# A change to a kernel

A Trainium2 kernel in raw Bass for eight cores. Each change is traced through the code before it is run; then its result is given, and at the end why.

## The inputs

The reference program's inputs, by name, type and shape, before any split over the cores:

~~~text
x: float32 [1, 96, 512, 512]
L0_conv_qkv_w: float32 [288, 96]
L0_conv_qkv_b: float32 [288]
L0_conv_dw_w: float32 [288, 1, 3, 3]
L0_conv_dw_b: float32 [288]
L0_conv_proj_w: float32 [96, 96]
L0_conv_proj_b: float32 [96]
L0_conv_temperature: float32 [6, 1, 1]
L0_conv_rel_bias_table: float32 [225, 6]
L0_ffn_W1: float32 [384, 96]
L0_ffn_b1: float32 [384]
L0_ffn_W2: float32 [96, 384]
L0_ffn_b2: float32 [96]
~~~

## The kernel

This version passes the check below. Parts that the changes do not touch are left out, as marked.

~~~python
import concourse.bass as bass
from concourse import mybir
from contextlib import ExitStack
FP32, FP16, FP8 = mybir.dt.float32, mybir.dt.float16, mybir.dt.float8e5
ALU, ACT, AX = mybir.AluOpType, mybir.ActivationFunctionType, mybir.AxisListType
CORES = 8
WS = 8
NP = WS * WS
NW = 8
PX = NW * NP
NQ = PX // 128
STEPS = (0, -1, 1)
XB = 4
CB = 2
OB = 2
def qkv_row_order(C, PC):
    rows = [range(0, C), range(2 * C, 2 * C + PC), range(C, 2 * C), range(2 * C + PC, 2 * C + 2 * PC),
            range(2 * C + 2 * PC, 3 * C)]
    return [i for r in rows for i in r]
def metaformer_block_kernel(nc, x_chan, x_pix, conv_rows, dw_taps, matrices, rel_table, out):
    N, C = x_chan.shape[0], x_chan.shape[1]
    HEADS = rel_table.shape[0]
    HD = C // HEADS
    PAIRS = HEADS // 2
    PC = 2 * HD
    KA = C + 1
    CONV = 3 * C
    WIDE = 2 * 128
    DY = 3 * CONV
    E = 128 - C
    KR = 3 * E + 6
    MT = (matrices.shape[1] - 128 - NW // 2 * PC - 7 - NP - C) // (1 + 128 + C)
    HID = MT * 128
    SIDE = 2 * WS - 1
    REL_RUN = (WS - 1) * SIDE + WS
    TILE_M = [C + PC, C + PC, PC]
    ctx = ExitStack()
    with ctx:
        ctx.enter_context(nc.allow_non_contiguous_dma(reason="small weights and the bias table"))
        def sb(name, shape, dt=FP32):
            return ctx.enter_context(nc.sbuf_tensor(name, shape, dt))
        def sem(name):
            return ctx.enter_context(nc.semaphore(name))
        mats = sb("mats", [128, matrices.shape[1]])
        at = 0
        def part(rows, cols):
            nonlocal at
            at += cols
            return mats[0:rows, at - cols:at]
# ... lines 50 to 55 left out
        w2_f = part(128, MT * C)
        eps = sb("eps", [128, 2, NQ])
        rows = sb("rows", [128, 3, C + 11])
        dw_all = sb("dw_all", [KA, 3, DY])
# ... lines 60 to 83 left out
        xc = sb("xc", [C, CB, PX])
        xp = sb("xp", [128, XB, NQ, C])
        ln_st, ln_mv = sb("ln_st", [128, 2, NQ, 6]), sb("ln_mv", [128, 2, NQ, 2])
        ln_var, ln_log, ln_y, ln_ta, ln_tb, ln_r, ln_nb = (
            sb(f"ln_{n}", [128, 2, NQ]) for n in ("var", "log", "y", "ta", "tb", "r", "nb"))
        xn = [sb(f"xn{i}", [128, NQ, C]) for i in (1, 2)]
        x1_pix = sb("x1_pix", [128, NQ, C])
        xa = sb("xa", [128, 2, PX], FP16)
        xb = sb("xb", [128, 2, PX], FP16)
# ... lines 93 to 130 left out
        fb16 = sb("fb16", [C, PX], FP16)
        o_sb = sb("o_sb", [C, OB, PX])
        conv_ps = [ctx.enter_context(nc.psum_tensor(f"conv_ps{j}", [128, PX], FP32)) for j in range(3)]
        turn_ps = ctx.enter_context(nc.psum_tensor("turn_ps", [128, 2, 512], FP32))
        wide_ps = ctx.enter_context(nc.psum_tensor("wide_ps", [128, 3, 512], FP32))
# ... lines 136 to 142 left out
        s_xp = [sem(f"s_xp{i}") for i in range(XB)]
        s_o = [sem(f"s_o{i}") for i in range(OB)]
        s_thirds = [sem(f"s_thirds{i}") for i in range(2)]
        s_kx = [sem(f"s_kx{i}") for i in range(2)]
        s_v = [sem(f"s_v{i}") for i in range(2)]
        names = ("cva cvb cvc qv kv v2 qsq ksq qss kss qkcl qkln qky qkta qktb qkr qn kn "
                 "tq tk qT kT sp p_sp z_sp rz_sp gps g_ch gm_ch gs_ch "
                 "e_ch z_ch rz_ch a_ch aT_ch vps vn ups u0 u1 attps att_sb yps x1 x2ps x2q hps h16 hb16 hq fps f16 "
                 "fb16 out xps1 xh_hi xh_lo xT2 xs2").split()
        names += "st1 st2 mv1 mv2 lnvar lnlog lny lnta lntb lnr lnnb xn1 xn2".split()
        done = {n: sem("s_" + n) for n in names}
        def after(eng, name, unit, per=1):
            if 0 <= unit < N:
                eng.wait_ge(done[name], (unit + 1) * per)
        def after_latest(eng, *steps):
            for step in steps:
                if 0 <= step[1] < N:
                    return after(eng, *step)
        def live(unit):
            return 0 <= unit < N
        LAG = 5
        def after_set(eng, name, u):
            eng.wait_ge(done[name], u + 1)
        def sides(u):
            return slice(0 if live(u) else 1, 2 if live(u - LAG) else 1)
        PARTS = [STEPS[i] + 1 for i in range(3)]
        UPPER_MOVES = 2
        MOVES = 8
        BIAS_MOVES = 3
        THIRDS = 5
        PARTED = HEADS
        def parted(eng, unit):
            if 0 <= unit < N:
                eng.wait_ge(s_kx[unit % 2], 16 * PARTED * (unit // 2 + 1))
        V_PARTS = 2 + NW // 2
        def gathered(eng, unit):
            if 0 <= unit < N:
                eng.wait_ge(s_v[unit % 2], 16 * V_PARTS * (unit // 2 + 1))
        ROW = WS * 2
        def by_pair(ap):
            return ap.rearrange("p (i r m) -> p i r m", r=WS, m=ROW)
        def unpaired(ap):
            return ap.rearrange("p (i n h) -> p i h n", n=NP, h=2)
        def both_heads():
            return wide_ps[0:C, 0:2, :].rearrange("p h (i a n) -> p (h i) a n", a=2, n=NP)
        def by_half(ap):
            return ap.rearrange("p (i h n) -> p i h n", n=NP, h=2)
        def per_window(ap):
            return ap.rearrange("p (w n) -> p w n", n=NP)
        SLOTS = range(-5, N - 3)
        LAST_SLOTS = range(N - 3, N + 2)
        def units(t):
            return t + 5, t + 4, t + 3, t + 2, t + 1, t, t - 1
        def last_units(t):
            return *units(t)[3:], (t - 2 if t > LAST_SLOTS[0] else -1)
        FILLS = 6
        PREPS = 6
        TURNS = 6
        block = ctx.enter_context(nc.Block())
        @block.sync
        def _(sp):
            def load_pix(u):
                if live(u):
                    after(sp, "xn1", u - XB, NQ)
                    sp.dma_start(xp[:, u % XB, :, :], x_pix[u]).then_inc(s_xp[u % XB], 16)
            def load_chan(u):
                if live(u):
                    after(sp, "x1", u - CB)
                    sp.dma_start(xc[:, u % CB, :], x_chan[u]).then_inc(s_xc[u % CB], 16)
            def part_heads(n):
                after(sp, "kn", n)
                after(sp, "sp", n - 2, PAIRS)
                for h in range(HEADS):
                    rows_h = slice(h * HD, (h + 1) * HD)
                    sp.dma_start(kx[rows_h, n % 2, :, h % 2, :], per_window(kn[rows_h, :])).then_inc(s_kx[n % 2], 16)
            def gather_v(n):
                after(sp, "qv", n)
                after(sp, "v2", n)
                after(sp, "kv", n)
                after(sp, "vps", n - 2)
                side = n % 2
                sp.dma_start(v_sb[0:PC, side, :], qv_sb[C:C + PC, side, :]).then_inc(s_v[side], 16)
                for i in range(NW // 2):
                    sp.dma_start(v_sb[2 * PC:C, side, i * 2 * NP:(i + 1) * 2 * NP],
                                 v2_sb[i * PC:(i + 1) * PC, side, :]).then_inc(s_v[side], 16)
                sp.dma_start(v_sb[PC:2 * PC, side, :], kv_sb[C:C + PC, side, :]).then_inc(s_v[side], 16)
            def move_thirds(a):
                after(sp, "xh_hi", a)
                side = a % 2
                sp.dma_start(xa[C:128, side, :], xa[E:2 * E, side, :]).then_inc(s_thirds[side], 16)
                sp.dma_start(xb[C:128, side, :], xa[0:E, side, :]).then_inc(s_thirds[side], 16)
                for dy in STEPS:
                    r0, r1 = max(0, -dy), WS - max(0, dy)
                    sp.dma_start(by_pair(xr[(dy + 1) * E:(dy + 2) * E, side, :])[:, :, r0:r1, :],
                                 by_pair(xa[2 * E:C, side, :])[:, :, r0 + dy:r1 + dy, :]).then_inc(s_thirds[side], 16)
            sp.dma_start(rows[:, :, :], conv_rows).then_inc(s_rows, 16)
            load_pix(0)
            sp.dma_start(dw_all[:, :, :].rearrange("p k o -> p (k o)"),
                         bass.AP(dw_taps.tensor, 0, [[0, KA], [1, 3 * DY]])).then_inc(s_taps, 16)
            load_pix(1)
            for half in range(2):
                for rn in range(WS):
                    p0 = half * NP + rn * WS
                    sp.dma_start(
                        rel_rows[p0:p0 + WS, :, 0:REL_RUN],
                        bass.AP(rel_table.tensor, rn * SIDE,
                                [[1, WS], [SIDE * SIDE, HEADS], [1, REL_RUN]])).then_inc(s_rel, 16)
            for u in range(2, XB):
                load_pix(u)
            sp.wait_ge(s_hi, 3)
            for dst in (conv_a, conv_b):
                sp.dma_start(dst[0:C, :, :], fold_hi[0:C, :, :]).then_inc(s_upper, 16)
            for dy in range(3):
                sp.dma_start(conv_r[3 * E + dy:3 * E + dy + 1, :], fold_hi[C:KA, dy, :]).then_inc(s_w, 16)
            sp.wait_ge(s_lo, 3)
            sp.dma_start(conv_b[C:128, :, :], fold_lo[0:E, :, :]).then_inc(s_w, 16)
            sp.dma_start(conv_a[C:128, :, :], fold_lo[E:2 * E, :, :]).then_inc(s_w, 16)
            for dy in range(3):
                sp.dma_start(conv_r[dy * E:(dy + 1) * E, :], fold_lo[2 * E:C, dy, :]).then_inc(s_w, 16)
            sp.wait_ge(s_fill, FILLS)
            for t in SLOTS:
                b, a, c, n, s, m, g = units(t)
                if live(n):
                    gather_v(n)
                    part_heads(n)
                if live(a):
                    move_thirds(a)
                load_chan(m + CB)
                if live(g):
                    after(sp, "out", g)
                    sp.dma_start(out[g], o_sb[:, g % OB, :]).then_inc(s_o[g % OB], 16)
                if a >= 0:
                    load_pix(a + XB)
            for t in LAST_SLOTS:
                n, s, m, g, f = last_units(t)
                if live(n):
                    gather_v(n)
                    part_heads(n)
                load_chan(m + CB)
                if live(f):
                    after(sp, "out", f)
                    sp.dma_start(out[f], o_sb[:, f % OB, :]).then_inc(s_o[f % OB], 16)
            for b in range(OB):
                sp.wait_ge(s_o[b], 16 * (N // OB))
        @block.scalar
        def _(act):
            act.dma_start(mats[:, :], matrices).then_inc(s_mats, 16)
            nc.scalar.preload_act_table_set("natural_log_exp_and_others")
            def guess(u):
                i = sides(u)
                after_set(act, "lnvar", u)
                nc.scalar.activation(ln_log[:, i, :], ln_var[:, i, :], ACT.Ln).then_inc(done["lnlog"], 1)
                after_set(act, "lnlog", u)
                nc.scalar.activation(ln_y[:, i, :], ln_log[:, i, :], ACT.Exp, scale=-0.5).then_inc(done["lny"], 1)
            act.wait_ge(s_turned, TURNS)
            nc.scalar.activation(wT[:, :], turn_ps[0:KA, 0, 0:CONV], ACT.Copy).then_inc(s_wT, 1)
            act.wait_ge(s_fill, FILLS)
            guess(0)
            for i, dy in enumerate(PARTS):
                act.wait_ge(s_fold, i + 1)
                nc.scalar.activation(fold_hi[:, dy, :], folded[:, dy, :], ACT.Copy).then_inc(s_hi, 1)
            def evacuate(u, j, dst, name, sq_name, sum_name):
                gathered(act, u - 2)
                nc.scalar.activation(by_half(dst[:, u % 2, :]), unpaired(conv_ps[j][:, :]), ACT.Copy,
                                     scale=unscale[:, j:j + 1]).then_inc(done[name], 1)
                after(act, sum_name, u - 1)
                nc.scalar.activation(qk_sq[:, j, :], conv_ps[j][0:C, :], ACT.Square,
                                     scale=unscale[0:C, j:j + 1]).then_inc(done[sq_name], 1)
            def evacuate_v2(c):
                after(act, "cvc", c)
                gathered(act, c - 2)
                nc.scalar.activation(v2_sb[:, c % 2, :].rearrange("p (h n) -> p h n", h=2),
                                     conv_ps[2][:, 0:2 * NP].rearrange("p (n h) -> p h n", h=2), ACT.Copy,
                                     scale=unscale[:, 2:3]).then_inc(done["v2"], 1)
            def spatial_exp(s, r):
                act.wait_ge(done["sp"], s * PAIRS + r + 1)
                nc.scalar.activation(p_sp[:, s % 2, r, :, :, :].rearrange("p w a n -> p (w a n)"), wide_ps[:, r, :],
                                     ACT.Exp).then_inc(done["p_sp"], 1)
            def weighted_v(m):
                after(act, "ups", m)
                nc.scalar.activation(per_window(u_sb), both_heads()[:, :, 0, :], ACT.Copy, scale=row_parity[:, 0:1])\
                   .then_inc(done["u0"], 1)
            def guess_norms(n):
                after(act, "qkcl", n)
                nc.scalar.activation(qk_ln[:, :, :], qk_cl[:, :, :], ACT.Ln).then_inc(done["qkln"], 1)
                after(act, "qkln", n)
                nc.scalar.activation(qk_y[:, :, :], qk_ln[:, :, :], ACT.Exp, scale=-0.5)\
                  .then_inc(done["qky"], 1)
            def spatial_exps(s):
                after(act, "ups", s - 2)
                after(act, "z_sp", s - 2)
                for r in range(PAIRS):
                    spatial_exp(s, r)
            def channel_exp(s):
                after(act, "gs_ch", s)
                nc.scalar.activation(e_ch[:, :, :], gs_ch[:, :, :], ACT.Exp).then_inc(done["e_ch"], 1)
            def attended(m):
                after(act, "attps", m)
                nc.scalar.activation(att_sb[:, :], wide_ps[0:C, 1, :], ACT.Copy).then_inc(done["att_sb"], 1)
            def eight_bits(g, bank):
                after(act, "x2ps", g)
                nc.scalar.activation(x2q[:, :], conv_ps[bank][0:C, :], ACT.Copy, saturate=False)\
                  .then_inc(done["x2q"], 1)
            def hidden_sums(g):
                after(act, "hps", g)
                nc.scalar.activation(h16[:, :, :], wide_ps[:, :, :], ACT.Copy).then_inc(done["h16"], 1)
            def turned_qk(n):
                after(act, "tq", n)
                nc.scalar.activation(qT[:, :, :].rearrange("p a c -> p (a c)"), turn_ps[:, 0, 0:NQ * C],
                                     ACT.Copy).then_inc(done["qT"], 1)
                after(act, "tk", n)
                nc.scalar.activation(kT[:, :, :].rearrange("p a c -> p (a c)"), turn_ps[:, 1, 0:NQ * C],
                                     ACT.Copy).then_inc(done["kT"], 1)
            def hidden_bits(g):
                after(act, "hb16", g, MT)
                nc.scalar.activation(hq[:, :, :], hb16[:, :, :], ACT.Copy, saturate=False)\
                  .then_inc(done["hq"], 1)
            def attended_pixels(m):
                after(act, "xT2", m)
                nc.scalar.activation(x1_pix[:, :, :].rearrange("p j c -> p (j c)"), conv_ps[2][:, 0:NQ * C],
                                     ACT.Copy).then_inc(done["xs2"], 1)
            def network_sums(g, bank):
                after(act, "fps", g)
                after(act, "fb16", g - 1)
                nc.scalar.activation(f16[:, :], bank[0:C, :], ACT.Copy).then_inc(done["f16"], 1)
            for t in SLOTS:
                b, a, c, n, s, m, g = units(t)
                if live(n):
                    after(act, "cvb", n)
                    evacuate(n, 1, kv_sb, "kv", "ksq", "kss")
                if live(c):
                    evacuate_v2(c)
                if live(n):
                    guess_norms(n)
                if live(m):
                    weighted_v(m)
                if live(s):
                    spatial_exps(s)
                if live(s):
                    channel_exp(s)
                if live(a):
                    after(act, "xps1", a)
                    nc.scalar.activation(xa[0:C, a % 2, :], conv_ps[1][0:C, :], ACT.Copy)\
                      .then_inc(done["xh_hi"], 1)
                if a == 0:
                    act.wait_ge(s_lo, 3)
                    for dy in range(3):
                        act.dma_start(conv_r[3 * E + 3 + dy:3 * E + 4 + dy, :], fold_lo[C:KA, dy, :])\
                           .then_inc(s_bias, 16)
                if live(g):
                    eight_bits(g, 2)
                if live(m):
                    attended(m)
                if live(n):
                    turned_qk(n)
                if live(g):
                    hidden_sums(g)
                if live(c):
                    after(act, "cva", c)
                    evacuate(c, 0, qv_sb, "qv", "qsq", "qss")
                if live(m):
                    attended_pixels(m)
                if live(g):
                    hidden_bits(g)
                if live(g):
                    network_sums(g, wide_ps[:, 2, :])
                if b > 0 and (live(b) or live(m)):
                    guess(b)
            for t in LAST_SLOTS:
                n, s, m, g, f = last_units(t)
                if live(n):
                    after(act, "cvb", n)
                    evacuate(n, 1, kv_sb, "kv", "ksq", "kss")
                if live(m):
                    weighted_v(m)
                if live(f):
                    network_sums(f, conv_ps[0])
                if live(n):
                    guess_norms(n)
                if live(s):
                    spatial_exps(s)
                if live(n):
                    turned_qk(n)
                if live(s):
                    channel_exp(s)
                if live(m):
                    attended(m)
                if live(g):
                    eight_bits(g, 1)
                if live(m):
                    attended_pixels(m)
                if live(g):
                    hidden_sums(g)
                if live(m):
                    guess(m + LAG)
                if live(g):
                    hidden_bits(g)
        @block.vector
        def _(dve):
            dve.wait_ge(s_rows, 16)
            for i, cols in enumerate((slice(0, KA), slice(C + 2, C + 11), slice(C + 1, C + 2))):
                last = nc.vector.tensor_reduce(row_max[:, :, i], rows[:, :, cols], AX.X, ALU.max,
                                               apply_absolute_value=True)
            last.then_inc(s_prep, 1)
            dve.wait_ge(s_prep, 1)
            nc.vector.tensor_tensor(row_scale[:, :], row_max[:, :, 0], row_max[:, :, 1], ALU.mult)\
              .then_inc(s_prep, 1)
            dve.wait_ge(s_prep, 2)
            nc.vector.tensor_tensor(row_scale[:, :], row_scale[:, :], row_max[:, :, 2], ALU.add)\
              .then_inc(s_prep, 1)
            dve.wait_ge(s_prep, 3)
# ... lines 454 to 467 left out
            def statistics(i, u, src):
                for j in range(NQ):
                    nc.vector.bn_stats(ln_st[:, i - 1, j, :], src(j)).then_inc(done[f"st{i}"], 1)
                after(dve, f"st{i}", u, NQ)
                for j in range(NQ):
                    nc.vector.bn_aggr(ln_mv[:, i - 1, j, :], ln_st[:, i - 1, j, :]).then_inc(done[f"mv{i}"], 1)
            def variances(u):
                i = sides(u)
                after(dve, "mv1", u, NQ)
                after(dve, "mv2", u - LAG, NQ)
                nc.vector.tensor_tensor(ln_var[:, i, :], ln_mv[:, i, :, 1], eps[:, i, :], ALU.add)\
                  .then_inc(done["lnvar"], 1)
            def refine(u, step):
                i = sides(u)
                if step == 0:
                    after_set(dve, "lny", u)
                    nc.vector.scalar_tensor_tensor(ln_ta[:, i, :], ln_y[:, i, :], -0.5, ln_y[:, i, :],
                                                   ALU.mult, ALU.mult).then_inc(done["lnta"], 1)
                if step == 1:
                    after_set(dve, "lnta", u)
                    nc.vector.tensor_tensor(ln_tb[:, i, :], ln_var[:, i, :], ln_ta[:, i, :], ALU.mult)\
                      .then_inc(done["lntb"], 1)
                if step == 2:
                    after_set(dve, "lntb", u)
                    after(dve, "xn1", u - 1, NQ)
                    after(dve, "xn2", u - 1 - LAG, NQ)
                    nc.vector.scalar_tensor_tensor(ln_r[:, i, :], ln_tb[:, i, :], 1.5, ln_y[:, i, :],
                                                   ALU.add, ALU.mult).then_inc(done["lnr"], 1)
                if step == 3:
                    after_set(dve, "lnr", u)
                    nc.vector.scalar_tensor_tensor(ln_nb[:, i, :], ln_mv[:, i, :, 0], -1.0, ln_r[:, i, :],
                                                   ALU.mult, ALU.mult).then_inc(done["lnnb"], 1)
            def sum_squares(n, half, sq_name, name):
                after(dve, sq_name, n)
                nc.vector.tensor_reduce(qk_ss[:, half, :].rearrange("p (i h) -> p i h", h=2),
                                        unpaired(qk_sq[:, half, :]), AX.X, ALU.add).then_inc(done[name], 1)
            def refine_all(u):
                for step in range(4):
                    refine(u + LAG, step)
            def refine_norms(u, step):
                if step == 0:
                    after(dve, "qky", u)
                    nc.vector.scalar_tensor_tensor(qk_ta[:, :, :], qk_y[:, :, :], -0.5, qk_y[:, :, :],
                                                   ALU.mult, ALU.mult).then_inc(done["qkta"], 1)
                if step == 1:
                    after(dve, "qkta", u)
                    nc.vector.tensor_tensor(qk_tb[:, :, :], qk_ta[:, :, :], qk_cl[:, :, :], ALU.mult)\
                      .then_inc(done["qktb"], 1)
                if step == 2:
                    after(dve, "qktb", u)
                    nc.vector.scalar_tensor_tensor(qk_r[:, :, :], qk_tb[:, :, :], 1.5, qk_y[:, :, :],
                                                   ALU.add, ALU.mult).then_inc(done["qkr"], 1)
            def unit_norm(n, j, dst, src, name):
                nc.vector.tensor_tensor(per_window(dst), per_window(src[0:C, n % 2, :]),
                                        qk_r[:, j, :].unsqueeze(2).to_broadcast([C, NW, NP]),
                                        ALU.mult).then_inc(done[name], 1)
            def fold(i, dy):
                def tiles(ap):
                    return ((ap[:, 0:3 * WIDE], 0, WIDE), (ap[:, 3 * WIDE:DY], WIDE, CONV))
# ... lines 527 to 538 left out
            def lower_half(i, dy):
                dve.wait_ge(s_hi, i + 1)
                nc.vector.tensor_tensor(fold_lo[:, dy, :], folded[:, dy, :], fold_hi[:, dy, :], ALU.subtract)\
                  .then_inc(s_lo, 1)
            def setup_between(b, s):
# ... lines 544 to 586 left out
                if s == 0:
                    dve.wait_ge(s_ffn, 3)
                    dve.wait_ge(s_fill, FILLS)
            def clamp_squares(n):
                after(dve, "kss", n)
                nc.vector.tensor_scalar(qk_cl[:, :, :], qk_ss[:, :, :], 1e-24, None, ALU.max)\
                  .then_inc(done["qkcl"], 1)
            def scale_scores(s):
                after(dve, "gps", s)
                nc.vector.scalar_tensor_tensor(
                    g_ch[:, :, :].rearrange("p (h w) c -> p h (w c)", h=2), turn_ps[0:C, :, 0:NW // 2 * PC],
                    temp_col, head_mask.unsqueeze(1).to_broadcast([C, 2, NW // 2 * PC]),
                    ALU.mult, ALU.add).then_inc(done["g_ch"], 1)
            def channel_max(s):
                after(dve, "g_ch", s)
                nc.vector.tensor_reduce(gm_ch[:, :], g_ch[:, :, :], AX.X, ALU.max).then_inc(done["gm_ch"], 1)
            def norm_q(n):
                after(dve, "sp", n - 2, PAIRS)
                after(dve, "tq", n - 2)
                after(dve, "qkr", n)
                unit_norm(n, 0, qn[:, n % 2, :], qv_sb, "qn")
            def norm_k(n):
                after(dve, "tk", n - 1)
                parted(dve, n - 1)
                unit_norm(n, 1, kn[:, :], kv_sb, "kn")
            def shift_scores(s):
                after(dve, "gm_ch", s)
                nc.vector.tensor_tensor(gs_ch[:, :, :], g_ch[:, :, :],
                                        gm_ch[:, :].unsqueeze(2).to_broadcast([C, NW, PC]),
                                        ALU.subtract).then_inc(done["gs_ch"], 1)
            def channel_sums(s):
                after(dve, "e_ch", s)
                nc.vector.tensor_reduce(z_ch[:, :], e_ch[:, :, :], AX.X, ALU.add).then_inc(done["z_ch"], 1)
            def channel_inverse(s):
                after(dve, "z_ch", s)
                nc.vector.reciprocal(rz_ch[:, :], z_ch[:, :]).then_inc(done["rz_ch"], 1)
            def channel_weights(s):
                after(dve, "rz_ch", s)
                nc.vector.tensor_tensor(a_ch[:, :, :], e_ch[:, :, :],
                                        rz_ch[:, :].unsqueeze(2).to_broadcast([C, NW, PC]),
                                        ALU.mult).then_inc(done["a_ch"], 1)
            def add_input(m):
                after(dve, "yps", m)
                dve.wait_ge(s_xc[m % CB], 16 * (m // CB + 1))
                after(dve, "out", m - 2)
                nc.vector.scalar_tensor_tensor(x1[:, m % 2, :], conv_ps[2][0:C, :], proj_bias,
                                               xc[:, m % CB, :], ALU.add, ALU.add).then_inc(done["x1"], 1)
            def hidden_bias(g):
                after(dve, "h16", g)
                for j in range(MT):
                    nc.vector.tensor_scalar(hb16[:, j, :], h16[:, j, :], b1_f[:, j:j + 1], 0.0,
                                            ALU.add, ALU.max).then_inc(done["hb16"], 1)
            def spatial_sums(s):
                after(dve, "p_sp", s, PAIRS)
                nc.vector.tensor_reduce(z_sp[:, :, :, :].rearrange("p r w a -> p (r w a)"),
                                        p_sp[:, s % 2, :, :, :, :].rearrange("p r w a n -> p (r w a) n"), AX.X, ALU.add)\
                  .then_inc(done["z_sp"], 1)
            def turn_weights(s):
                after(dve, "a_ch", s)
                for r in range(PAIRS):
                    ch = slice(r * PC, (r + 1) * PC)
                    nc.vector.transpose(aT_ch[ch, s % 2, :, ch], a_ch[ch, :, :]).then_inc(done["aT_ch"], 1)
            def spatial_inverse(s):
                after(dve, "z_sp", s)
                nc.vector.reciprocal(rz_sp[:, :, :, :], z_sp[:, :, :, :].rearrange("p r w a -> p w r a"))\
                  .then_inc(done["rz_sp"], 1)
            def statistics_2(m):
                after(dve, "xs2", m)
                statistics(2, m, lambda j: x1_pix[:, j, :])
            def divide_v(s):
                after(dve, "rz_sp", s)
                after(dve, "vps", s)
                nc.vector.tensor_tensor(
                    vn[:, :, :].rearrange("p w (h d) -> p (w h) d", d=HD),
                    turn_ps[:, 0, 0:NQ * C].rearrange("p (h d) -> p h d", d=HD),
                    rz_sp[:, :, :, :].rearrange("p w r a -> p (w r a)").unsqueeze(2)
                    .to_broadcast([128, NW // 2 * HEADS, HD]), ALU.mult).then_inc(done["vn"], 1)
            def second_heads(m):
                after(dve, "u0", m)
                nc.vector.scalar_tensor_tensor(per_window(u_sb), both_heads()[:, :, 1, :], row_parity[:, 1:2],
                                               per_window(u_sb), ALU.mult, ALU.add).then_inc(done["u1"], 1)
            def network_bias(g):
                after(dve, "f16", g)
                after(dve, "out", g - 1)
                nc.vector.tensor_scalar(fb16[:, :], f16[:, :], b2_f[:, 0:1], None, ALU.add)\
                  .then_inc(done["fb16"], 1)
            for t in SLOTS:
                b, a, c, n, s, m, g = units(t)
                if live(n):
                    sum_squares(n, 0, "qsq", "qss")
                    sum_squares(n, 1, "ksq", "kss")
                    clamp_squares(n)
                if a > 0 and (live(a) or live(g)):
                    for step in range(4):
                        refine(a, step)
                if live(n):
                    refine_norms(n, 0)
                    refine_norms(n, 1)
                if live(m):
                    second_heads(m)
                if live(n):
                    refine_norms(n, 2)
                if live(s):
                    scale_scores(s)
                    channel_max(s)
                if live(n):
                    norm_q(n)
                if live(s):
                    shift_scores(s)
                if live(n):
                    norm_k(n)
                if live(b):
                    dve.wait_ge(s_xp[b % XB], 16 * (b // XB + 1))
                    statistics(1, b, lambda j: xp[:, b % XB, j, :])
                if live(s):
                    channel_sums(s)
                    channel_inverse(s)
                if live(a):
                    after(dve, "xh_hi", a)
                    nc.vector.tensor_tensor(xb[0:C, a % 2, :], conv_ps[1][0:C, :], xa[0:C, a % 2, :],
                                            ALU.subtract).then_inc(done["xh_lo"], 1)
                if live(s):
                    channel_weights(s)
                    spatial_sums(s)
                if live(m):
                    add_input(m)
                if live(g):
                    hidden_bias(g)
                if live(s):
                    turn_weights(s)
                setup_between(b, s)
                if live(s):
                    spatial_inverse(s)
                if live(m):
                    statistics_2(m)
                if b > 0 and (live(b) or live(m)):
                    variances(b)
                if live(s):
                    divide_v(s)
                if live(g):
                    network_bias(g)
            for t in LAST_SLOTS:
                n, s, m, g, f = last_units(t)
                if live(n):
                    sum_squares(n, 0, "qsq", "qss")
                if live(n):
                    refine_all(g)
                if live(n):
                    sum_squares(n, 1, "ksq", "kss")
                    clamp_squares(n)
                if live(s):
                    scale_scores(s)
# ... lines 739 to 744 left out
                    channel_max(s)
                if live(n):
                    norm_k(n)
                if live(f):
                    network_bias(f)
                if live(m):
                    second_heads(m)
                if live(s):
                    shift_scores(s)
                    channel_sums(s)
                if live(s):
                    channel_inverse(s)
                    channel_weights(s)
                    spatial_sums(s)
                    turn_weights(s)
                if live(m):
                    add_input(m)
                if live(s):
                    spatial_inverse(s)
                    divide_v(s)
                if live(m):
                    statistics_2(m)
                    variances(m + LAG)
                if live(g):
                    hidden_bias(g)
                if live(m):
                    refine_all(m)
        @block.gpsimd
        def _(pool):
            fills = ((b_scaled[:, :, :], 0.0), (eps[:, 0, :], 1e-6), (eps[:, 1, :], 1e-5),
                     (xr[0:3 * E, :, :], 0.0), (kx[:, :, :, :, :], 0.0), (aT_ch[:, :, :, :], 0.0))
            for i, (dst, value) in enumerate(fills):
                nc.gpsimd.memset(dst, value).then_inc(s_fill, 1)
                pool.wait_ge(s_fill, i + 1)
            def normalise(i, u, src):
                after_set(pool, "lnnb", u if i == 1 else u + LAG)
                for j in range(NQ):
                    nc.gpsimd.tensor_scalar(xn[i - 1][:, j, :], src(j), ln_r[:, i - 1, j:j + 1],
                                            ln_nb[:, i - 1, j:j + 1], ALU.mult, ALU.add).then_inc(done[f"xn{i}"], 1)
            def add_residual(g):
                after(pool, "fb16", g)
                if g >= OB:
                    pool.wait_ge(s_o[g % OB], 16 * (g // OB))
                nc.gpsimd.tensor_tensor(o_sb[:, g % OB, :], x1[:, g % 2, :], fb16[:, :], ALU.add)\
                  .then_inc(done["out"], 1)
            for t in SLOTS:
                b, a, c, n, s, m, g = units(t)
                if live(g):
                    normalise(2, g, lambda j: x1_pix[:, j, :])
                if live(a):
                    after(pool, "xps1", a - 1)
                    normalise(1, a, lambda j: xp[:, a % XB, j, :])
                if live(g):
                    add_residual(g)
            for t in LAST_SLOTS:
                n, s, m, g, f = last_units(t)
                if live(n):
                    normalise(2, g, lambda j: x1_pix[:, j, :])
                if live(f):
                    add_residual(f)
                if live(m):
                    after(pool, "x2ps", g)
                    normalise(2, m, lambda j: x1_pix[:, j, :])
        @block.tensor
        def _(pe):
            mm = nc.tensor.matmul
            pe.wait_ge(s_mats, 16)
            pe.wait_ge(s_prep, PREPS)
            for i, src in enumerate((w_scaled, b_scaled)):
                for j, rows_j in enumerate(TILE_M):
                    o0 = j * TILE_M[0]
                    nc.tensor.transpose(turn_ps[0:KA, i, o0:o0 + rows_j], src[0:rows_j, j, :],
                                        ident[0:rows_j, 0:rows_j]).then_inc(s_turned, 1)
            def conv(c, j, first, last):
                def cols(dx):
                    return slice((dx + 1) * WIDE + j * 128, (dx + 1) * WIDE + (j + 1) * 128)
                for k in range(first, last + 1):
                    dy, dx = (STEPS[k // 3], STEPS[k % 3]) if k < 9 else (0, STEPS[k - 9])
                    r0, r1, c0, c1 = max(0, -dy), WS - max(0, dy), max(0, -dx), WS - max(0, dx)
                    def grid(ap, dr, dc):
                        return by_pair(ap)[:, :, r0 + dr:r1 + dr, (c0 + dc) * 2:(c1 + dc) * 2]
                    dst = grid(conv_ps[j][:, :], 0, 0)
                    def shifted(x):
                        return grid(x[:, c % 2, :], dy, dx)
                    if k < 9:
                        mm(dst, conv_a[:, dy + 1, cols(dx)], shifted(xa), start=(k == 0), stop=False)
                        mm(dst, conv_b[:, dy + 1, cols(dx)], shifted(xb), start=False, stop=False)
                    else:
                        step = mm(dst, conv_r[:, cols(dx)], shifted(xr), start=False, stop=(k == 11))
                if last == 11:
                    step.then_inc(done[("cva", "cvb")[j]], 1)
            def conv2(c):
                for k in range(12):
                    dy, dx = (STEPS[k // 3], STEPS[k % 3]) if k < 9 else (0, STEPS[k - 9])
                    r0, r1, c0, c1 = max(0, -dy), WS - max(0, dy), max(0, -dx), WS - max(0, dx)
                    cols = slice(3 * WIDE + (dx + 1) * PC, 3 * WIDE + (dx + 2) * PC)
                    if k < 9:
                        both = ((conv_a[:, dy + 1, cols], xa), (conv_b[:, dy + 1, cols], xb))
                    else:
                        both = ((conv_r[:, cols], xr),)
                    for w, x in both:
                        for i in range(NW // 2):
                            def grid(ap, dr, dc):
                                rows = ap.rearrange("p (r m) -> p r m", m=ROW)
                                return rows[:, r0 + dr:r1 + dr, (c0 + dc) * 2:(c1 + dc) * 2]
                            last = mm(grid(conv_ps[2][i * PC:(i + 1) * PC, 0:2 * NP], 0, 0), w,
                                      grid(x[:, c % 2, i * 2 * NP:(i + 1) * 2 * NP], dy, dx),
                                      start=(k == 0 and x is xa), stop=(k == 11))
                last.then_inc(done["cvc"], 1)
            def to_pixels(dst, src):
                for j in range(NQ):
                    last = nc.tensor.transpose(dst[:, j * C:(j + 1) * C], src[:, j * 128:(j + 1) * 128],
                                               ident[0:C, 0:C])
                return last
            def to_channels(dst, src):
                for j in range(NQ):
                    last = nc.tensor.transpose(dst[:, j * 128:(j + 1) * 128], src[:, j, :], ident)
                return last
            def scores(s):
                for w in range(NW):
                    half, col = w % 2 * NP, w // 2 * 2 * NP
                    for r in range(PAIRS):
                        ch = slice(r * PC, (r + 1) * PC)
                        last = mm(wide_ps[half:half + NP, r, col:col + 2 * NP], qn[ch, s % 2, w * NP:(w + 1) * NP],
                                  kx[ch, s % 2, w, :, :].rearrange("p a n -> p (a n)"),
                                  start=False, stop=(w >= NW - 2))
                        if w == NW - 1:
                            last.then_inc(done["sp"], 1)
            def biases(s):
                if s == 0:
                    pe.wait_ge(s_rel16, 1)
                for r in range(PAIRS):
                    mm(wide_ps[:, r, :].rearrange("p (w n) -> p w n", n=2 * NP),
                       fold16[:, :, :].rearrange("p h n -> p (h n)"),
                       rel_both[:, 2 * r:2 * r + 2, :].rearrange("p a n -> p (a n)").unsqueeze(1)
                       .to_broadcast([128, NW // 2, 2 * NP]), start=True, stop=False)
            def weigh_v(m):
                after(pe, "vn", m)
                after_latest(pe, ("h16", m - 2), ("p_sp", m, PAIRS))
                for w in range(NW // 2):
                    for r in range(PAIRS):
                        for h in range(2):
                            px = slice(h * NP, (h + 1) * NP)
                            last = mm(wide_ps[r * PC:(r + 1) * PC, h, w * 2 * NP:(w + 1) * 2 * NP],
                                      vn[px, w, r * PC:(r + 1) * PC],
                                      p_sp[px, m % 2, r, w, :, :].rearrange("p a n -> p (a n)"),
                                      start=True, stop=True)
                last.then_inc(done["ups"], 1)
            def channel_scores(s):
                after_latest(pe, ("qsq", s + 1), ("kT", s))
                for i in range(NW // 2):
                    for h in range(2):
                        p = slice(h * NP, (h + 1) * NP)
                        for r in range(PAIRS):
                            ch = slice(r * PC, (r + 1) * PC)
                            last = mm(turn_ps[ch, h, i * PC:(i + 1) * PC], qT[p, i, ch], kT[p, i, ch],
                                      start=True, stop=True)
                last.then_inc(done["gps"], 1)
            def spatial_scores(s):
                after(pe, "u1", s - 1)
                biases(s)
                parted(pe, s)
                after(pe, "qn", s)
                scores(s)
            def weigh_channels(m):
                if live(m + 1):
                    pe.wait_ge(done["p_sp"], (m + 1) * PAIRS + 2)
                after(pe, "u1", m)
                after(pe, "aT_ch", m, PAIRS)
                for i in range(NW):
                    w = i % (NW // 2) * 2 + i // (NW // 2)
                    last = mm(wide_ps[0:C, 1, w * NP:(w + 1) * NP], aT_ch[:, m % 2, i, :],
                              u_sb[:, i * NP:(i + 1) * NP], start=True, stop=True)
                last.then_inc(done["attps"], 1)
            def turn_normalised(g, bank):
                if not live(g + 5):
                    after(pe, "xn2", g, NQ)
                after(pe, "v2", g + 4)
                if bank == 1:
                    after(pe, "ksq", g + 3)
                to_channels(conv_ps[bank][0:C, :], xn[1]).then_inc(done["x2ps"], 1)
            def hidden_layer(g):
                after(pe, "x2q", g)
                after(pe, "att_sb", g + 1)
                if g == 0:
                    pe.wait_ge(s_ffn, 2)
                for j in range(MT):
                    last = mm(wide_ps[:, j, :], w1T[:, j * 128:(j + 1) * 128], x2q[:, :], start=True, stop=True)
                last.then_inc(done["hps"], 1)
            def project(m):
                if not live(m - 1) or not live(m + 3):
                    after(pe, "att_sb", m)
                    after(pe, "v2", m + 3)
                mm(conv_ps[2][0:C, :], projT, att_sb[:, :], start=True, stop=True).then_inc(done["yps"], 1)
            def turn_qk(n):
                after(pe, "kn", n)
                after(pe, "g_ch", n - 1)
                to_pixels(turn_ps[:, 0, :], qn[:, n % 2, :]).then_inc(done["tq"], 1)
                to_pixels(turn_ps[:, 1, :], kn).then_inc(done["tk"], 1)
            def turn_attended(m):
                after(pe, "x1", m)
                to_pixels(conv_ps[2], x1[:, m % 2, :]).then_inc(done["xT2"], 1)
            def output_layer(g, bank):
                after(pe, "hq", g)
                for j in range(MT):
                    last = mm(bank[0:C, :], w2T[:, j * C:(j + 1) * C], hq[:, j, :],
                              start=(j == 0), stop=(j == MT - 1))
                last.then_inc(done["fps"], 1)
            def turn_v(s):
                after(pe, "kT", s + 1)
                if not live(s + 1):
                    after(pe, "g_ch", s)
                gathered(pe, s)
                to_pixels(turn_ps[:, 0, :], v_sb[:, s % 2, :]).then_inc(done["vps"], 1)
            for t in SLOTS:
                b, a, c, n, s, m, g = units(t)
                if live(c):
                    if c == 0:
                        pe.wait_ge(s_edge, 1)
                        pe.wait_ge(s_upper, 16 * UPPER_MOVES)
                        pe.wait_ge(s_w, 16 * MOVES)
                        pe.wait_ge(s_bias, 16 * BIAS_MOVES)
                        after(pe, "xh_lo", c)
                    pe.wait_ge(s_thirds[c % 2], 16 * THIRDS * (c // 2 + 1))
                    after(pe, "xs2", g)
                    conv2(c)
                    after(pe, "qsq", n)
                    conv(c, 0, 0, 4)
                if live(m):
                    weigh_v(m)
                if live(s):
                    channel_scores(s)
                if live(c):
                    conv(c, 0, 5, 8)
                if live(s):
                    spatial_scores(s)
                if live(c):
                    conv(c, 0, 9, 11)
                if live(a):
                    after(pe, "xn1", a, NQ)
                    after(pe, "ksq", n)
                    to_channels(conv_ps[1][0:C, :], xn[0]).then_inc(done["xps1"], 1)
                if live(g):
                    turn_normalised(g, 2)
                if live(m):
                    weigh_channels(m)
                if live(n):
                    turn_qk(n)
                if live(g):
                    hidden_layer(g)
                if live(m):
                    project(m)
                if live(a):
                    after(pe, "xh_lo", a)
                if live(c):
                    conv(c, 1, 0, 2)
                if live(m):
                    turn_attended(m)
                if live(c):
                    conv(c, 1, 3, 8)
                if live(s):
                    turn_v(s)
                if live(g):
                    output_layer(g, wide_ps[:, 2, :])
                if live(c):
                    conv(c, 1, 9, 11)
            for t in LAST_SLOTS:
                n, s, m, g, f = last_units(t)
                if live(m):
                    weigh_v(m)
                if live(f):
                    output_layer(f, conv_ps[0])
                if live(s):
                    channel_scores(s)
                    spatial_scores(s)
                if live(g):
                    turn_normalised(g, 1)
                if live(m):
                    weigh_channels(m)
                if live(n):
                    turn_qk(n)
                if live(s):
                    turn_v(s)
                if live(m):
                    project(m)
                if live(g):
                    hidden_layer(g)
                if live(m):
                    turn_attended(m)
def kernel(x, L0_conv_qkv_w, L0_conv_qkv_b, L0_conv_dw_w, L0_conv_dw_b, L0_conv_proj_w, L0_conv_proj_b,
           L0_conv_temperature, L0_conv_rel_bias_table, L0_ffn_W1, L0_ffn_b1, L0_ffn_W2, L0_ffn_b2):
    import numpy as np
    from concourse.bass_utils import run_bass_kernel_spmd
    x = np.asarray(x)
    _, C, H, Wd = x.shape
    heads = L0_conv_temperature.shape[0]
    hd = C // heads
    pc, hid = 2 * hd, L0_ffn_W1.shape[0]
    mt = hid // 128
    strips = x[0].reshape(C, CORES, H // CORES // WS, WS, Wd // WS // NW, NW, WS)
    strips = strips.transpose(1, 2, 4, 0, 5, 3, 6).reshape(CORES, -1, C, PX)
    by_pair = x[0].reshape(C, CORES, H // CORES // WS, WS, Wd // WS // NW, NW // 2, 2, WS)
    by_pair = by_pair.transpose(1, 2, 4, 0, 5, 3, 7, 6).reshape(CORES, -1, C, NQ, 128)
    by_pixel = by_pair.transpose(0, 1, 4, 3, 2)
    order = qkv_row_order(C, pc)
    by_row = np.concatenate([np.asarray(L0_conv_qkv_w), np.asarray(L0_conv_qkv_b)[:, None],
                             np.asarray(L0_conv_dw_b)[:, None], np.asarray(L0_conv_dw_w).reshape(3 * C, 9)], 1)[order]
# ... lines 1052 to 1080 left out
    args = [nc.dram_tensor(n, a.shape, mybir.dt.from_np(a.dtype), kind="ExternalInput").ap()
            for n, a in per_core[0].items()]
    args.append(nc.dram_tensor("out_0", per_core[0]["x_chan"].shape, FP32, kind="ExternalOutput").ap())
# ... lines 1084 to 1089 left out
~~~

## The check

Each version is built for the chip and then run in the instruction-level simulator with its race detector on. The run must end, and the outputs must be finite and agree with the reference within bounds. A version can fail by a data race, a semaphore race, a deadlock, NaN or inf, wrong values, a read of memory that it has not written, or a refusal by the build. The simulator fills memory that was never written with NaN and refuses most reads of bytes that still belong to an earlier tile. The race detector takes semaphore waits and drains, with what follows from them, as order. Queue order serves between TensorE's matmuls and transposes, except in the row-tile case below; on another engine it does not order a compute instruction's write after an earlier compute instruction's read, whatever the distance. It also counts as data races, when nothing orders them, two engines on one PSUM bank and 32-partition quadrant, reads included; two matmuls from different row tiles of one tiling mode into one bank and quadrant; and two Pool instructions in which different Q7 cores both read or both write the same 16 partitions, the cores being counted from each operand's start partition. A wait on an engine's compute instruction covers its earlier compute instructions. Most reads of SBUF or PSUM bytes last written under another tensor's name are refused, padding included.

## Change 1, to the kernel above

~~~diff
--- before.py
+++ after.py
@@ -264,13 +264,14 @@
                 b, a, c, n, s, m, g = units(t)
                 if live(n):
                     gather_v(n)
-                    part_heads(n)
                 if live(a):
                     move_thirds(a)
+                if live(n):
+                    part_heads(n)
                 load_chan(m + CB)
-                if live(g):
-                    after(sp, "out", g)
-                    sp.dma_start(out[g], o_sb[:, g % OB, :]).then_inc(s_o[g % OB], 16)
+                if live(g - 1):
+                    after(sp, "out", g - 1)
+                    sp.dma_start(out[g - 1], o_sb[:, (g - 1) % OB, :]).then_inc(s_o[(g - 1) % OB], 16)
                 if a >= 0:
                     load_pix(a + XB)
             for t in LAST_SLOTS:
@@ -279,9 +280,9 @@
                     gather_v(n)
                     part_heads(n)
                 load_chan(m + CB)
-                if live(f):
-                    after(sp, "out", f)
-                    sp.dma_start(out[f], o_sb[:, f % OB, :]).then_inc(s_o[f % OB], 16)
+                if live(g - 1):
+                    after(sp, "out", g - 1)
+                    sp.dma_start(out[g - 1], o_sb[:, (g - 1) % OB, :]).then_inc(s_o[(g - 1) % OB], 16)
             for b in range(OB):
                 sp.wait_ge(s_o[b], 16 * (N // OB))
         @block.scalar
@@ -400,10 +401,10 @@
                 if live(c):
                     after(act, "cva", c)
                     evacuate(c, 0, qv_sb, "qv", "qsq", "qss")
+                if live(g):
+                    hidden_bits(g)
                 if live(m):
                     attended_pixels(m)
-                if live(g):
-                    hidden_bits(g)
                 if live(g):
                     network_sums(g, wide_ps[:, 2, :])
                 if b > 0 and (live(b) or live(m)):
@@ -674,11 +675,12 @@
                 b, a, c, n, s, m, g = units(t)
                 if live(n):
                     sum_squares(n, 0, "qsq", "qss")
-                    sum_squares(n, 1, "ksq", "kss")
-                    clamp_squares(n)
                 if a > 0 and (live(a) or live(g)):
                     for step in range(4):
                         refine(a, step)
+                if live(n):
+                    sum_squares(n, 1, "ksq", "kss")
+                    clamp_squares(n)
                 if live(n):
                     refine_norms(n, 0)
                     refine_norms(n, 1)
@@ -789,19 +791,19 @@
                   .then_inc(done["out"], 1)
             for t in SLOTS:
                 b, a, c, n, s, m, g = units(t)
-                if live(g):
-                    normalise(2, g, lambda j: x1_pix[:, j, :])
                 if live(a):
                     after(pool, "xps1", a - 1)
                     normalise(1, a, lambda j: xp[:, a % XB, j, :])
                 if live(g):
-                    add_residual(g)
+                    normalise(2, g, lambda j: x1_pix[:, j, :])
+                if live(g - 1):
+                    add_residual(g - 1)
             for t in LAST_SLOTS:
                 n, s, m, g, f = last_units(t)
                 if live(n):
                     normalise(2, g, lambda j: x1_pix[:, j, :])
-                if live(f):
-                    add_residual(f)
+                if live(g - 1):
+                    add_residual(g - 1)
                 if live(m):
                     after(pool, "x2ps", g)
                     normalise(2, m, lambda j: x1_pix[:, j, :])
@@ -917,8 +919,7 @@
                               u_sb[:, i * NP:(i + 1) * NP], start=True, stop=True)
                 last.then_inc(done["attps"], 1)
             def turn_normalised(g, bank):
-                if not live(g + 5):
-                    after(pe, "xn2", g, NQ)
+                after(pe, "xn2", g, NQ)
                 after(pe, "v2", g + 4)
                 if bank == 1:
                     after(pe, "ksq", g + 3)
@@ -997,11 +998,11 @@
                 if live(a):
                     after(pe, "xh_lo", a)
                 if live(c):
-                    conv(c, 1, 0, 2)
+                    conv(c, 1, 0, 4)
                 if live(m):
                     turn_attended(m)
                 if live(c):
-                    conv(c, 1, 3, 8)
+                    conv(c, 1, 5, 8)
                 if live(s):
                     turn_v(s)
                 if live(g):
~~~

### Trace

Step 1. The hunks, in order.
- SP, SLOTS: `move_thirds(a)` now precedes `part_heads(n)` (s_thirds, s_kx; xa, xb, xr, kx). The output store moves from unit g to g-1 (o_sb, s_o, "out").
- SP, LAST_SLOTS: the store of f becomes a store of g-1.
- Scalar: `hidden_bits(g)` goes before `attended_pixels(m)` (hq, x1_pix, conv_ps[2]).
- Vector: refine(a) goes before `sum_squares(n, 1, ...)` and the clamp (ln_*, qk_ss, qk_cl).
- Pool, SLOTS: normalise(1, a) goes before normalise(2, g), and add_residual is now for g-1. In LAST_SLOTS f becomes g-1.
- PE: `turn_normalised` always waits on xn2. conv(c, 1) is split at 4/5 instead of 2/3, around `turn_attended`.

Step 2. Unit coverage of the output. In slot t, g-1 = t-2. SLOTS ends at t = N-4, so it covers units up to N-6. LAST_SLOTS runs from N-3 to N+1 and covers N-5 to N-1. The old f was -1 at t = N-3 and t-2 afterwards, so the only new trip there is N-5, the unit that SLOTS no longer handles. Each unit is added once and stored once, on Pool and on SP alike. The final `sp.wait_ge(s_o[b], 16 * (N // OB))` therefore sees the same total.

Step 3. Does the later residual still protect x1? `add_input(m)` has `after(dve, "out", m - 2)` before it writes x1[:, m % 2]. Unit m-2 is now added in Pool's slot m, the same slot. For t = 2, Vector waits for out count 1, which is add_residual(0) in Pool slot 2. Data is safe by that wait. Can Pool reach it? Before it Pool needs xps1(5) (PE slot 1), lnnb count 7 (refine(6), Vector slot 2, ahead of add_input), fb16(0) (`network_bias`, end of Vector slot 1), and for units from OB on, the store of unit u-2. None of these lies behind add_input(2). At t = N-3, out(N-5) needs lnnb from `refine_all(g)`, which is early in Vector's slot, and fb16(N-5) from slot N-4. No cycle is found.

Step 4. fb16 and f16 are single buffers. `network_bias(g)` waits on out(g-1), which Pool issues in the same slot after the two normalises. Those need only refine(a), done earlier. `network_sums` keeps its wait on fb16(g-1). Pool's x1 read is covered because fb16(g-1) is a Vector increment later than x1(g-1). In LAST_SLOTS at t = N-2, network_bias(N-4) waits on out(N-5), which Pool issued in slot N-3.

Step 5. o_sb. add_residual(u) waits on `s_o[u % OB]` at 16*(u//OB). For u = 4, that is 32: the stores of 0 and 2. Store 2 is issued in SP slot 4, while add_residual(4) is in Pool slot 6. SP ahead of store 2 in slot 4 waits on x1(4) through load_chan(6). x1(4) waits on out(2), and out(2) waits on store 0 only. That chain ends.

Step 6. SP: thirds before heads. `move_thirds(a)` waits on xh_hi(a). On Scalar that lies behind spatial_exps(s), hence sp(s), hence `parted(pe, s)`. With s = n-1, those heads were issued in the previous slot. Nothing ahead of xh_hi(a) needs s_kx of n: norm_k(n) asks for `parted(dve, n - 1)`. Do the moves overwrite data still in use? Side a % 2 was last read by the convolution of unit a-2, in PE's slot t-1. xh_hi(a) follows xps1(a), a PE instruction issued later, and a wait on it covers the earlier ones. part_heads retains its own waits on kn and sp(n-2).

Step 7. Pool order and the new PE wait. The old code could skip the xn2 wait because xn1(a) came later on Pool. With the order reversed that inference fails, but `after(pe, "xn2", g, NQ)` is now unconditional. PE waits on xn1(a) and then xn2(g), the order in which Pool produces them.

The overwrite of xn[1] in normalise(2, g) must follow PE's turn of g-1. It waits on lnnb(a), which depends on lny(a) from Scalar at the end of slot t-1, after eight_bits(g-1) with its wait on x2ps(g-1). That is ordered. xn[0] keeps `after(pool, "xps1", a - 1)`.

x1_pix is read by normalise(2, g) and rewritten by attended_pixels(m). That write waits on xT2(m), which PE issues after the xn2(g) wait. Its read after write is covered too, since guess at the end of slot t-1 is after attended_pixels(g) on Scalar and feeds lny(a). Consecutive Pool operands all start at partition 0, so Q7 cores keep to their own partitions, as the Trainium skill describes the mapping on its GPSIMD Engine Reference page.

Step 8. Scalar swap. hidden_bits(g) waits on hb16(g, MT). On Vector, hidden_bias(g) stands after add_input(m) and before statistics_2(m), the consumer of xs2(m). Would add_input(m) need attended_pixels(m)? It needs yps, s_xc and out only; yps follows `attended`, issued earlier on Scalar. hidden_bias needs h16, also earlier. No cycle. hq of g-1 was read by output_layer(g-1), whose fps network_sums(g-1) awaited. conv2 in the next slot waits on xs2 directly, so the later evacuation of conv_ps[2] is still waited for.

Step 9. Vector order. refine(a) needs lny(a), and at step 2 xn1(a-1) and xn2(a-6), all from slot t-1. clamp_squares waits on kss, whose wait covers qss. Same-queue overwrites on Vector need a wait or an explicit drain: ln_mv, read at step 3, is rewritten by bn_aggr only after st1 (side 0) or st2 (side 1), a later Vector increment. qk_cl of n-1 was read by Scalar before qky(n-1), which Vector awaited, and by Vector before its qktb wait. ln_r and ln_nb are rewritten only after both xn waits. For a = 0 or when the block is skipped, nothing moves.

Step 10. The PE split. conv(c, 1, 0, 4) and (5, 8) still cover k = 0 to 8, with start only at k = 0 in conv_ps[1]. turn_attended writes conv_ps[2], another bank, so its clearing of written bits does not reach the open group. `after(pe, "xh_lo", a)` still precedes the first matmul into conv_ps[1]. x1(m) on Vector does not depend on taps 3 and 4.

Step 11. `setup_between` is partly left out, but its position among the Vector calls is after hidden_bias and before statistics_2 in both versions, and the moved blocks lie before it.

Step 12. Weighing. No fault was found. The riskiest place is normalise(2, g) issued after normalise(1, a), with xn[1] read by PE and x1_pix rewritten by Scalar. It is closed by the unconditional `after(pe, "xn2", g, NQ)`. The next riskiest is the residual delayed into the slot of add_input(m), closed by `after(dve, "out", m - 2)` without a cycle. The forecast is that this version passes, with some risk left in an unseen transitive order.

Verdict before the run: it passes the check (chance of passing: 88 in 100).

### Result

The version passed the check. It also gave the right result on a Trainium2 chip.

## Why change 1 passed

A near version failed with a data race:

~~~text
RaceCondition: Single-core race (core 0)
READ(xn2) without proper synchronization with prior op WRITE(xn2) which is Pool instruction #35, but this READ is only synchronized with Pool instructions through #34.
Prior Instruction I-11265 :  PL TensorScalarPtr out=[dt.float32@xn2_set:[[384, 128], [1, 96]]] in=[dt.float32@x1_pix_set:[[384, 128], [1, 96]], dt.float32@ln_r_set+4:[[8, 128], [1, 1]], dt.float32@ln_nb_set+4:[[8, 128], [1, 1]]] op0=AluOpType.mult reverse0=False op1=AluOpType.add reverse1=False apply_transpose=False is_tensor_scalar_addr=False is_scalar_tensor_tensor=False is_tensor_tensor_scan=False negate_second_output=False  update:S[s_xn2]++1
[cut]
~~~

From that version to this one:

~~~diff
--- before.py
+++ after.py
@@ -265,7 +265,8 @@
                 if live(n):
                     gather_v(n)
-                    part_heads(n)
                 if live(a):
                     move_thirds(a)
+                if live(n):
+                    part_heads(n)
                 load_chan(m + CB)
                 if live(g - 1):
@@ -401,8 +402,8 @@
                     after(act, "cva", c)
                     evacuate(c, 0, qv_sb, "qv", "qsq", "qss")
+                if live(g):
+                    hidden_bits(g)
                 if live(m):
                     attended_pixels(m)
-                if live(g):
-                    hidden_bits(g)
                 if live(g):
                     network_sums(g, wide_ps[:, 2, :])
@@ -919,6 +920,5 @@
                 last.then_inc(done["attps"], 1)
             def turn_normalised(g, bank):
-                if not live(g + 5):
-                    after(pe, "xn2", g, NQ)
+                after(pe, "xn2", g, NQ)
                 after(pe, "v2", g + 4)
                 if bank == 1:
@@ -999,9 +999,9 @@
                     after(pe, "xh_lo", a)
                 if live(c):
-                    conv(c, 1, 0, 2)
+                    conv(c, 1, 0, 4)
                 if live(m):
                     turn_attended(m)
                 if live(c):
-                    conv(c, 1, 3, 8)
+                    conv(c, 1, 5, 8)
                 if live(s):
                     turn_v(s)
~~~

`turn_normalised` has PE read `xn[1]`, which Pool writes in `normalise(2, g)`. The original code skipped the xn2 wait while `live(g + 5)`. In SLOTS, g + 5 equals a, Pool issued `normalise(2, g)` before `normalise(1, a)`, and PE had already waited `after(pe, "xn1", a, NQ)`. By the check's rule, a wait on an engine's compute instruction covers its earlier compute instructions, so the xn1 wait covered xn2.

This change puts `normalise(1, a)` first on Pool, so that cover is gone. The line that keeps it right is the unconditional `after(pe, "xn2", g, NQ)`, which waits for all 4 instructions of unit g.

The near version keeps `if not live(g + 5):` with Pool in the new order. Its message says so: the READ of xn2 is ordered only through Pool instruction #34, and the WRITE is #35. The write takes `ln_r_set+4`, side 1 with j = 0, the first instruction of a `normalise(2, ...)`. #34 is then likely the last `normalise(1, a)` instruction before it, and the unit is likely g = 0. The deciding rule is the check's, and the message confirms it.

The added wait closes no cycle: `normalise(2, g)` needs lnnb(a), from `refine(a)` early in Vector's slot, and Pool issues xn1(a) before it.

The trace in hindsight. The forecast was right. Step 7 decided it: it saw that the reversed Pool order removes the inference from xn1 to xn2, and that the wait is now unconditional. The near version's message confirms that. Step 4 is false at "Those need only refine(a), done earlier": `normalise(1, a)` is also preceded by `after(pool, "xps1", a - 1)`, which step 3 had listed. The slot, unit and semaphore numbers of steps 2, 3, 5, 6 and 9 recount correctly. The passing run settles the doubts about a cycle through the delayed `add_residual(g - 1)` and about an unseen transitive order in the simulator. Step 11 rested on the partly left-out `setup_between`, using only its printed position.

To carry over. When two producers on one engine are swapped, find every consumer that waited only on the later one and relied on it to cover the earlier, and check that it now has a wait of its own, also where that wait stood under a condition.
